# A change to a kernel

A Trainium2 kernel in raw Bass. Each change is traced through the code before it is run; then its result is given, and at the end why.

## The inputs

From the reference program:

~~~python
kernel_name = 'mk_perceiver_d2_seqx_r8_4eccc6'
~~~

The reference program's inputs, by name, type and shape:

~~~text
x: float32 [8, 32, 256]
ctx_2048: float32 [8, 512, 256]
mask_BxS2_bk0: bool [8, 512]
L0_attn_norm_w: float32 [256]
L0_attn_norm_b: float32 [256]
L0_attn_x_proj_w: float32 [256, 256]
L0_attn_dt_proj_w: float32 [256, 128]
L0_attn_dt_proj_b: float32 [256]
L0_attn_A_log: float32 [256, 64]
L0_attn_D_param: float32 [256]
L0_attn_out_proj_w: float32 [256, 256]
L0_ffn_gate_w: float32 [256, 64]
L0_ffn_bias: float32 [64]
L0_ffn_w_gate: float32 [64, 256, 96]
L0_ffn_w_up: float32 [64, 256, 96]
L0_ffn_w_down: float32 [64, 96, 256]
L0_ffn_ws_gate: float32 [256, 96]
L0_ffn_ws_up: float32 [256, 96]
L0_ffn_ws_down: float32 [96, 256]
L1_xattn_Wq: float32 [256, 256]
L1_xattn_bq: float32 [256]
L1_xattn_Wkv: float32 [256, 512]
L1_xattn_bkv: float32 [512]
L1_xattn_Wp: float32 [256, 256]
L1_xattn_bp: float32 [256]
L1_attn_W_in: float32 [1024, 256]
L1_attn_conv_w: float32 [512, 1, 4]
L1_attn_conv_b: float32 [512]
L1_attn_W_out: float32 [256, 512]
L1_attn_W_mlp1: float32 [1024, 256]
L1_attn_W_mlp2: float32 [256, 1024]
L1_ffn_gate_weight: float32 [16, 256]
L1_ffn_w_gate: float32 [16, 256, 176]
L1_ffn_w_up: float32 [16, 256, 176]
L1_ffn_w_down: float32 [16, 176, 256]
L1_ffn_ws_gate: float32 [256, 352]
L1_ffn_ws_up: float32 [256, 352]
L1_ffn_ws_down: float32 [352, 256]
~~~

## The kernel

This version passes the check below. Parts that the changes do not touch are left out, as marked.

~~~python
import concourse.bass as bass
from concourse import mybir
from contextlib import ExitStack
F32 = mybir.dt.float32
BF16 = mybir.dt.bfloat16
F16 = mybir.dt.float16
I16 = mybir.dt.int16
I32 = mybir.dt.int32
ALU = mybir.AluOpType
ACT = mybir.ActivationFunctionType
AX = mybir.AxisListType
ds = bass.ds
P = 128
B, L, D = 8, 32, 256
T = B * L
TC = T // P
KC = D // P
S = 512
NK = B * S
NKC = NK // P
LN_EPS = 1e-5
NEG = 1e30
ROUND = 12582912.0
N = 64
RANK = 128
K_PARTS = 3
KPS = 2
EARLY_PROJECTED = 5
FIRST_HALVES = ((0, 0), (0, 1), (1, 0), (1, 1), (2, 0))
SECOND_HALVES = ((2, 1), (3, 0), (3, 1), (4, 0), (4, 1))
E0, K0, F0 = 64, 6, 96
G0, KG0 = 8, 4
CAP0 = 2 * (T * K0 // E0)
SCALE0 = 2.5
E1, K1, F1 = 16, 4, 176
SHARED1 = 3
CHUNKS1 = SHARED1 + E1 * F1 // P
SLOT1 = 2 * KC * P + D
LOAD1 = 5
SLOT0 = 2 * KC * 4 * F0 + 4 * D
SHARED0 = 2 * KC * F0 + D
RMAX = bass.bass_isa.ReduceOp.absmax
H, HD = 16, 16
INNER = 512
CONV = 4
MLP = 4 * D
class Steps:
    def __init__(self, eng, sem):
        self.eng, self.sem, self.n = eng, sem, 0
    def __call__(self, ins):
        self.n += 1
        ins.then_inc(self.sem, 1)
        self.eng.wait_ge(self.sem, self.n)
class LayerNorm:
    def __init__(self, nc, sb, sem, name):
        self.nc = nc
        self.stats = sb(name + "_stats", [P, TC, 6], F32)
        self.mv = sb(name + "_mean_var", [P, TC, 2], F32)
        self.ve = sb(name + "_var_eps", [P, TC], F32)
        self.std = sb(name + "_std", [P, TC], F32)
        self.rstd = sb(name + "_rstd", [P, TC], F32)
        self.var_ready = sem(name + "_var_ready")
# ... lines 63 to 80 stand in the diff
            if each is not None:
                last.then_inc(each, 1)
        if each is not None:
            return
        if done is None:
# ... lines 86 to 91 stand in the diff
def transpose_tokens(nc, psum_bank, src, ident):
    out = psum_bank.rearrange("p (k t) -> p k t", k=KC)
    for t in range(TC):
        for k in range(KC):
            last = nc.tensor.transpose(out[:, k, t * P:(t + 1) * P], src[:, t, k * P:(k + 1) * P], ident[:, :])
    return last
def keep_warm(nc, g, bank, count, width=4):
    moving = g["onesb"][:, :].unsqueeze(1).to_broadcast([P, width, P])
    for _ in range(count):
        nc.tensor.matmul(bank[:, 0:width * P].rearrange("p (a b) -> p a b", a=width), g["identb"][:, :], moving,
                         start=True, stop=True)
def project_half(nc, g, out, ctxT, part):
    cols = slice(part * D, (part + 1) * D)
    for j in range(KPS):
        for k in range(KC):
            nc.tensor.matmul(out[:, j, :], ctxT[:, k, j * P:(j + 1) * P], g["wkv"][:, k, cols], start=(k == 0), stop=False)
        last = nc.tensor.matmul(out[:, j, :], g["onesb"][0:K_PARTS * 32, :], g["bias_rows"][:, cols], start=False, stop=True)
    return last
def early_half(nc, pe, g, n, bank, ctxT):
    part = (FIRST_HALVES + SECOND_HALVES)[n][1]
    if n >= 2:
        pe.wait_ge(g["early_read"], n - 1)
    project_half(nc, g, bank.rearrange("p (c n) -> p c n", n=D), ctxT, part).then_inc(g["early_psum"], 1)
def keep_half(nc, act, g, n, bank):
    m, part = (FIRST_HALVES + SECOND_HALVES)[n]
    if part == 0:
        dst = g["early_k"][m][:, :, :]
    elif m < 2:
        dst = g["early_v"][:, m * KPS:(m + 1) * KPS, :]
    else:
        dst = g["v"][:, m * KPS:(m + 1) * KPS, :]
    act.wait_ge(g["early_psum"], n + 1)
    nc.scalar.activation(dst, bank.rearrange("p (c n) -> p c n", n=D), ACT.Copy).then_inc(g["early_read"], 1)
def scope(nc):
    ctx = ExitStack()
    def sb(name, shape, dt=F32):
        return ctx.enter_context(nc.sbuf_tensor(name, shape, dt))
    def banks(name):
        return ctx.enter_context(nc.psum_tensor(name, [P, 8, 512], F32))
    def sem(name):
        return ctx.enter_context(nc.semaphore(name))
    return ctx, sb, banks, sem
def setup_stage(nc, d, g, sb, sem):
    g["x"] = sb("x_residual", [P, TC, D])
    g["ident"] = sb("ident", [P, P])
    g["identb"] = sb("ident_bf16", [P, P], BF16)
    g["ones"] = sb("ones", [P, P])
    g["onesb"] = sb("ones_bf16", [P, P], BF16)
    g["before"] = sb("before_bf16", [P, P], BF16)
    g["zeros"] = sb("zeros", [P, P])
    g["spare"] = sb("spare", [P, 10, KPS * D])
    g["early_k"] = [g["spare"][:, n, :].rearrange("p (c n) -> p c n", n=D) for n in range(3)]
    g["early_v"] = g["spare"][:, 3:5, :].rearrange("p m (c n) -> p (m c) n", n=D)
    g["wkv"] = g["spare"][:, 6:8, :]
    g["early_ctxT"] = [g["spare"][:, n, :].rearrange("p (k t) -> p k t", k=KC) for n in (8, 9)]
    g["bias_rows"] = sb("k_bias_rows", [K_PARTS * 32, 2 * D], BF16)
# ... lines 148 to 157 left out
def xattn0_stage(nc, d, g):
    ctx, sb, banks, sem = scope(nc)
    x, ident, identb = g["x"], g["ident"], g["identb"]
    with ctx:
# ... lines 162 to 175 left out
        ps = banks("a_psum")
# ... lines 177 to 199 left out
        g["spent"] = [chain, mask_in, xn_ready, xnT_psum, xnT_ready, scores_ready, max_ready, exp_ready, expT_psum,
                      expT_ready, read_ready, ln.var_ready, ln.std_ready, bkv_zero, bkv_in,
                      bias_part_ready] + ctxT_in + ctx_in + first_ctxT_in
        with nc.Block() as block:
            @block.sync
            def _(sp):
                sp.dma_start(x[:, :, :], d["x"].rearrange("(t p) c -> p t c", p=P)).then_inc(g["x_in"], 16)
                sp.dma_start(g["wkv"], d["wkv"]).then_inc(g["wkv_in"], 16)
                first, second = slice(0, KPS * P), slice(KPS * P, 3 * KPS * P)
                sp.dma_start(ctxT[:, :, first], d["ctxT"][:, :, first]).then_inc(first_ctxT_in[0], 16)
# ... lines 210 to 219 left out
            def _(pool):
                nc.gpsimd.memset(bkv[:, :], 0.0).then_inc(bkv_zero, 1)
                nc.gpsimd.memset(g["bias_rows"][:, :], 0.0).then_inc(bkv_zero, 1)
                for m in (ident, identb, g["zeros"]):
# ... lines 224 to 227 left out
                for m in (ident, identb):
# ... lines 229 to 234 left out
            def _(dve):
                step = Steps(dve, chain)
                dve.wait_ge(bkv_in, 16)
                for q in range(K_PARTS):
                    src = ([bkv] + bias_rest)[q]
                    nc.vector.tensor_copy(bias_part[q][:, :], src[:, :]).then_inc(bias_part_ready, 1)
                    if q < K_PARTS - 1:
                        dve.wait_ge(bias_part_ready, q + 1)
                        step(nc.vector.tensor_tensor(bias_rest[q][:, :], src[:, :], bias_part[q][:, :], ALU.subtract))
# ... lines 244 to 256 left out
                for t in range(TC):
                    dve.wait_ge(exp_ready, t + 1)
                    step(nc.vector.reciprocal(rden[:, t:t + 1], den[:, t:t + 1]))
# ... lines 260 to 264 left out
            def _(act):
# ... lines 266 to 272 left out
                def exps(t):
                    act.wait_ge(max_ready, t + 1)
                    nc.scalar.activation(ex[:, t, :], sc[:, t, :], ACT.Exp, bias=nmax[:, t:t + 1],
# ... lines 276 to 285 left out
                keep_half(nc, act, g, 1, early_banks[1])
                keep_half(nc, act, g, 2, early_banks[0])
                exps(0)
                keep_half(nc, act, g, 3, early_banks[1])
                keep_turned(0)
                exps(1)
                keep_half(nc, act, g, 4, early_banks[0])
                keep_turned(1)
            @block.tensor
            def _(pe):
                pe.wait_ge(consts, 9)
                pe.wait_ge(g["bias_ready"], K_PARTS)
                pe.wait_ge(g["wkv_in"], 16)
                def project_first(n):
                    m = FIRST_HALVES[n][0]
                    early_half(nc, pe, g, n, early_banks[n % 2], ctxT[:, :, m * KPS * P:(m + 1) * KPS * P])
                pe.wait_ge(first_ctxT_in[0], 16)
                project_first(0)
                pe.wait_ge(xn_ready, 1)
                transpose_tokens(nc, ps[:, 7, :], xn, ident).then_inc(xnT_psum, 1)
                project_first(1)
                pe.wait_ge(first_ctxT_in[1], 16)
                project_first(2)
                pe.wait_ge(xnT_ready, 1)
                for t in range(TC):
                    pe.wait_ge(ctxT_in[t], 16)
                    for j in range(B // TC):
                        b = t * (B // TC) + j
                        for k in range(KC):
                            last = nc.tensor.matmul(ps[j * L:(j + 1) * L, t, :], xnT[:, k, b * L:(b + 1) * L],
                                                    ctxT[:, k, b * S:(b + 1) * S], start=(k == 0), stop=(k == KC - 1))
                    last.then_inc(scores_ready, 1)
                    if t == 0:
                        project_first(3)
                for t in range(TC):
                    pe.wait_ge(exp_ready, t + 1)
                    for c in range(S // P):
                        last = nc.tensor.transpose(ps[:, 2 + t, c * P:(c + 1) * P], ex[:, t, c * P:(c + 1) * P],
                                                   ident[:, :])
                    last.then_inc(expT_psum, 1)
                    if t == 0:
                        project_first(4)
                for t in range(TC):
                    pe.wait_ge(expT_ready, t + 1)
                    pe.wait_ge(ctx_in[t], 16)
                    for j in range(B // TC):
                        b = t * (B // TC) + j
                        for c in range(S // P):
                            last = nc.tensor.matmul(ps[j * L:(j + 1) * L, 6 + t, 0:D], exT[:, t, c, j * L:(j + 1) * L],
                                                    ctxk[:, b * (S // P) + c, :], start=(c == 0), stop=(c == S // P - 1))
                    last.then_inc(read_ready, 1)
def scan_stage(nc, d, g):
    ctx, sb, banks, sem = scope(nc)
    x, ident = g["x"], g["ident"]
    DCH = D // P
# ... lines 341 to 349 stand in the diff
        outwT = sb("b_outwT", [P, KC, D])
        cols = sb("b_cols", [P, 4, DCH])
        A = sb("b_A", [P, DCH, N])
        z = sb("b_z", [P, TC, D])
        zn = sb("b_zn", [P, TC, D])
        znT = sb("b_znT", [P, KC, T])
        zDT = sb("b_zDT", [P, KC, T])
        drT = sb("b_drT", [P, T])
        dtT = sb("b_dtT", [P, DCH, T])
        dtxT = sb("b_dtxT", [P, DCH, T])
        dtx = sb("b_dtx", [P, TC, D])
        bc = sb("b_bc", [P, TC, 2 * N])
        cT = sb("b_cT", [N, T])
        bdiag = [sb(f"b_bdiag{t}", [P, N, P]) for t in range(TC)]
# ... lines 364 to 379 stand in the diff
        drT_ready = sem("b_drT_ready")
        bc_ready = sem("b_bc_ready")
        dt_psum = sem("b_dt_psum")
        cT_psum = sem("b_cT_psum")
        cT_ready = sem("b_cT_ready")
# ... lines 385 to 391 stand in the diff
        dtx_psum = sem("b_dtx_psum")
        dtx_ready = sem("b_dtx_ready")
        edges_ready = sem("b_edges_ready")
        A_ready = sem("b_A_ready")
        u_ready = sem("b_u_ready")
        dA_ready = sem("b_dA_ready")
        h_ready = sem("b_h_ready")
        hc_ready = sem("b_hc_ready")
        pair_ready = sem("b_pair_ready")
        pool_diag_ready = sem("b_pool_diag_ready")
        act_diag_ready = sem("b_act_diag_ready")
        y_added = sem("b_y_added")
        y_psum = sem("b_y_psum")
# ... lines 405 to 412 stand in the diff
        def tiles_of(body):
            for m in range(DCH * TILES):
                body(m // TILES, m % TILES, m, m % UN)
        def diagonals(t, lo, hi):
            axes = [P, hi - lo, P]
            return nc.gpsimd.tensor_tensor(bdiag[t][:, lo:hi, :], ident[:, :].unsqueeze(1).to_broadcast(axes),
                                           bc[:, t, lo:hi].unsqueeze(2).to_broadcast(axes), ALU.mult)
        with nc.Block() as block:
            @block.sync
            def _(sp):
                for dst, name in ((xpT, "xprojT"), (dtwT, "dtwT"), (cols, "cols0"), (A, "A_log"), (outwT, "outwT")):
                    sp.dma_start(dst[:], d[name]).then_inc(w_in, 16)
                for s in range(2):
                    sp.dma_start(g["early_ctxT"][s], context_cols(d, 2 + s)).then_inc(g["early_ctxT_in"][s], 16)
                sp.wait_ge(cT_ready, 1)
                sp.dma_start(d["c_scratch"], cT[:, :]).then_inc(cT_stored, 16)
                sp.wait_ge(cT_stored, 16)
                src = d["c_scratch"].rearrange("(g n) t -> g (n t)", n=NT)
                for q in range(4):
                    part = slice(q * TILES // 4, (q + 1) * TILES // 4)
                    sp.dma_start(cb[:, part, :], src[part, :].partition_broadcast(P)).then_inc(cb_in, 16)
                    sp.wait_ge(cb_in, 16 * (q + 1))
            @block.gpsimd
            def _(pool):
                for spent in spent_before:
                    pool.sem_clear(spent)
                for s in range(2):
                    edge = dA[s][:, :].rearrange("p (s t) -> p s t", t=L)[:, :, 0:1]
                    nc.gpsimd.memset(edge, 0.0).then_inc(edges_ready, 1)
                pool.wait_ge(bc_ready, 1)
                for lo in range(0, POOLED, CHUNK):
                    for t in range(TC):
                        diagonals(t, lo, lo + CHUNK).then_inc(pool_diag_ready, 1)
                def scale_by_c(c, n, m, s):
                    if c == 0:
                        pool.wait_ge(cb_in, n // (TILES // 4) * 16 + 16)
                    pool.wait_ge(h_ready, m + (UN + 1))
                    hv = h[s][:, :].rearrange("p (t n q) -> p t n q", t=TC, n=NT)
                    cv = cb[:, n:n + 1, :].rearrange("p o (n t q) -> p (o t) n q", t=TC, n=NT)
                    nc.gpsimd.tensor_tensor(hv, hv, cv, ALU.mult).then_inc(hc_ready, 1)
                tiles_of(scale_by_c)
# ... lines 454 to 494 stand in the diff
                    dve.wait_ge(u_ready, m + 1)
                    dve.wait_ge(dA_ready, m * NT + NT)
                    dve.wait_ge(y_added, m + 1)
                    nc.vector.tensor_tensor_scan(h[s][:, :], dA[s % 2][:, :], ps[:, 2 * (s % 2):2 * (s % 2) + 2, :]
                                                 .rearrange("p a b -> p (a b)"), 0.0, ALU.mult, ALU.add).then_inc(h_ready, 1)
                def pair(m, s):
                    dve.wait_ge(hc_ready, m + 1)
                    hv = h[s][:, :].rearrange("p (t n q) -> p t n q", t=TC, n=NT)
                    nc.vector.tensor_tensor(hv[:, :, 0:NT // 2], hv[:, :, 0:NT // 2], hv[:, :, NT // 2:NT],
                                            ALU.add).then_inc(pair_ready, 1)
                def scan_ahead(c, n, m, s):
                    if m + 1 < DCH * TILES:
                        scan(m + 1)
                    pair(m, s)
                scan(0)
                tiles_of(scan_ahead)
                dve.wait_ge(y_psum, DCH)
                nc.vector.tensor_copy(yT[:, DCH - 1, :], ps[:, 4 + DCH - 1, 0:T]).then_inc(yT_ready, 1)
                dve.wait_ge(out_psum, 1)
                step(nc.vector.tensor_tensor(x[:, :, :], x[:, :, :], ps[:, 6:8, 0:D], ALU.add))
            @block.scalar
            def _(act):
                astep = Steps(act, achain)
                lnA.scalar(act)
                lnB.scalar(act)
                act.wait_ge(w_in, 80)
                astep(nc.scalar.activation(A[:, :, :], A[:, :, :], ACT.Exp))
                astep(nc.scalar.activation(A[:, :, :], A[:, :, :], ACT.Copy, scale=-1.0))
                act.wait_ge(dt_psum, 1)
                for k in range(DCH):
                    astep(nc.scalar.activation(sp_l[:, k, :], ps[:, 4, k * T:(k + 1) * T], ACT.Abs,
# ... lines 526 to 546 stand in the diff
                        nc.scalar.activation(out[:, :, j, :, 1:L], src, ACT.Exp,
                                             scale=A[:, c, n * NT + j:n * NT + j + 1]).then_inc(dA_ready, 1)
                    for at in late[first + m * SPARE:first + (m + 1) * SPARE]:
                        diagonal(*at)
                    if m == TILES + UN:
                        act.wait_ge(y_psum, 1)
                        nc.scalar.activation(yT[:, 0, :], ps[:, 4, 0:T], ACT.Copy).then_inc(yT_ready, 1)
                tiles_of(decay)
# ... lines 555 to 565 stand in the diff
                for t in range(TC):
                    for k in range(KC):
                        last = nc.tensor.matmul(ps[:, 3, t * 2 * N:(t + 1) * 2 * N], znT[:, k, t * P:(t + 1) * P],
                                                xpT[:, k, RANK:D], start=(k == 0), stop=(k == KC - 1))
                last.then_inc(proj_psum, 1)
                pe.wait_ge(drT_ready, 1)
                for k in range(DCH):
                    last = nc.tensor.matmul(ps[:, 4, k * T:(k + 1) * T], dtwT[:, k * P:(k + 1) * P], drT[:, :],
                                            start=True, stop=True)
                last.then_inc(dt_psum, 1)
                pe.wait_ge(bc_ready, 1)
                for t in range(TC):
# ... lines 578 to 595 stand in the diff
                        pe.wait_ge(pool_diag_ready, (n * NT // CHUNK + 1) * TC)
                    elif c == 0:
                        pe.wait_ge(act_diag_ready, (n * NT + NT - POOLED) * TC)
                    for t in range(TC):
                        last = nc.tensor.matmul(ps[:, 2 * (s % 2) + t, :], dtx[:, t, c * P:(c + 1) * P],
                                                bdiag[t][:, n * NT:n * NT + NT, :], start=True, stop=True)
                    last.then_inc(u_ready, 1)
                def project(c):
                    pe.wait_ge(yT_ready, c + 1)
                    for t in range(TC):
                        last = nc.tensor.matmul(ps[:, 6 + t, 0:D], yT[:, c, t * P:(t + 1) * P], outwT[:, c, :],
                                                start=(c == 0), stop=(c == DCH - 1))
                    return last
                def sum_states(c, n, m, s):
                    if m + 2 < DCH * TILES:
                        pe.wait_ge(h_ready, m + (UN + 1))
                        drive(m + 2)
                    elif m + 2 == DCH * TILES:
                        project(0)
                    pe.wait_ge(pair_ready, m + 1)
                    hv = h[s][:, :].rearrange("p (t n q) -> p n t q", t=TC, n=NT)
                    for j in range(NT // 2):
                        last = nc.tensor.matmul(ps[:, 4 + c, 0:T], ident[:, :], hv[:, j], start=False, stop=False,
                                                skip_group_check=True)
                    last.then_inc(y_added, 1)
                    if n == TILES - 1:
                        nc.tensor.matmul(ps[:, 4 + c, 0:T], g["zeros"][:, :], zDT[:, c, :], start=False, stop=True,
                                         skip_group_check=True).then_inc(y_psum, 1)
                for m in range(2):
                    drive(m)
                tiles_of(sum_states)
                project(1).then_inc(out_psum, 1)
def route1_logits(nc, dve, step, r, sem_max):
    dve.wait_ge(r.logits_ready, 1)
    step(nc.vector.tensor_reduce(r.nmax[:, :], r.logits_psum, AX.X, ALU.max, negate=True))
    step(nc.vector.tensor_tensor(r.scores[:, :, :], r.logits_psum,
                                 r.nmax[:, :].unsqueeze(2).to_broadcast([P, TC, E1]), ALU.add))
    nc.vector.tensor_copy(r.logit[:, :, :], r.scores[:, :, :]).then_inc(sem_max, 1)
def route1(nc, dve, step, r, sem_exp):
    dve.wait_ge(sem_exp, 1)
    step(nc.vector.tensor_reduce(r.sum[:, :], r.scores[:, :, :], AX.X, ALU.add))
    step(nc.vector.reciprocal(r.sum[:, :], r.sum[:, :]))
    step(nc.vector.tensor_tensor(r.ext[:, :, 0:E1], r.scores[:, :, :],
                                 r.sum[:, :].unsqueeze(2).to_broadcast([P, TC, E1]), ALU.mult))
    for t in range(TC):
        step(nc.vector.max(r.top[:, t, :], r.ext[:, t, :]))
        step(nc.vector.match_replace(r.rep[:, t, :], r.top[:, t, :], r.ext[:, t, :], -1.0))
    step(nc.vector.tensor_tensor(r.sel[:, :, :], r.rep[:, :, 0:E1], r.ext[:, :, 0:E1], ALU.not_equal))
    nc.vector.tensor_tensor(r.w[:, :, :], r.sel[:, :, :], r.ext[:, :, 0:E1], ALU.mult).then_inc(r.w_ready, 1)
class Space:
    pass
GRP = 4
NGRP = E0 // GRP
PAIRS = GRP // 2
SLOTS = GRP * CAP0
# ... lines 651 to 660 left out
def route0(nc, step, r, sem_sel):
    step(nc.vector.tensor_tensor(r.ext[:, :, 0:E0], r.scores[:, :, :],
                                 r.bias[:, :].unsqueeze(1).to_broadcast([P, TC, E0]), ALU.add))
# ... lines 664 to 683 left out
def weigh0(nc, step, r, sem_w):
    step(nc.vector.tensor_tensor(r.w[:, :, :], r.sel[:, :, :], r.scores[:, :, :], ALU.mult))
    step(nc.vector.tensor_reduce(r.sum[:, :], r.w[:, :, :], AX.X, ALU.add))
    step(nc.vector.reciprocal(r.sum[:, :], r.sum[:, :]))
# ... lines 688 to 690 left out
def split_weights(nc, dve, w, parts, rests, part_ready, rest_ready):
    for q in range(K_PARTS):
# ... lines 693 to 696 left out
        if q < K_PARTS - 1:
            dve.wait_ge(part_ready, q + 1)
            nc.vector.tensor_tensor(rests[q], src, parts[q], ALU.subtract).then_inc(rest_ready, 1)
BACKS = 5
def moe0_stage(nc, d, g):
    ctx, sb, banks, new_sem = scope(nc)
    g["spent_late"] = []
    def sem(name):
        g["spent_late"].append(new_sem(name))
        return g["spent_late"][-1]
    x, ident = g["x"], g["ident"]
    XT, GU, AT, ST, OUT, ACC = range(6)
    with ctx:
# ... lines 710 to 740 left out
        r.bias = sb("c_bias", [P, E0])
# ... lines 742 to 753 left out
        ps = banks("c_psum")
# ... lines 755 to 760 left out
        out_psum = ps[:, OUT, :].rearrange("p (q c) -> p q c", q=PAIRS)
# ... lines 762 to 809 left out
        with nc.Block() as block:
            @block.sync
            def _(sp):
                sp.dma_start(gate_w[:, :, :], d["gatec"]).then_inc(small_in, 16)
                sp.dma_start(r.bias[:, :], d["bias0"]).then_inc(small_in, 16)
# ... lines 815 to 825 left out
            def _(pool):
# ... lines 827 to 836 left out
                nc.gpsimd.tensor_tensor(xr[:, :, :], xn[:, :, :], xp[0][:, :, :], ALU.subtract).then_inc(rest_ready, 1)
                pool.wait_ge(part_ready, 2)
                pool.wait_ge(rest_ready, 1)
                nc.gpsimd.tensor_tensor(xp[2][:, :, :], xr[:, :, :], xp[1][:, :, :], ALU.subtract).then_inc(part_ready, 1)
                for spent in g["spent"]:
                    pool.sem_clear(spent)
                pool.wait_ge(g["early_read"], len(FIRST_HALVES))
                nc.gpsimd.tensor_copy(g["v"][:, 0:2 * KPS, :], g["early_v"]).then_inc(g["early_v_copied"], 1)
                def split_out2(grp):
                    s = grp % 2
                    pool.wait_ge(out1_ready, grp + 1)
                    nc.gpsimd.tensor_tensor(out[s][:, 2], out_rest[s][:, :, :], out[s][:, 1], ALU.subtract).then_inc(out2_ready, 1)
                for it in range(NGRP + 4):
# ... lines 850 to 852 left out
                    if at == 0 and 0 <= m < EARLY_PROJECTED:
                        pool.wait_ge(part0_ready, m + 1)
                        pool.wait_ge(kq_ready, m + 1)
                        nc.gpsimd.tensor_tensor(rest[m % 2][:, :, :], g["early_k"][m][:, :, :], g["early_parts"][m][:, 0],
                                                ALU.subtract).then_inc(krest_ready, 1)
                    if at == 1 and 0 <= m < EARLY_PROJECTED:
                        pool.wait_ge(part1_ready, m + 1)
                        pool.wait_ge(krest_ready, m + 1)
                        nc.gpsimd.tensor_tensor(g["early_parts"][m][:, 2], rest[m % 2][:, :, :], g["early_parts"][m][:, 1],
                                                ALU.subtract).then_inc(g["early_split"], 1)
                pool.wait_ge(g["early_split"], EARLY_PROJECTED)
            @block.vector
            def _(dve):
# ... lines 866 to 875 left out
                def choose(grp):
                    if grp >= 3:
                        dve.wait_ge(back_done, grp - 2)
                    for t in range(TC):
                        last = nc.vector.tensor_tensor(
                            pick[grp % 3][:, t, :, 0:CAP0], slot[:, :].unsqueeze(1).to_broadcast([P, GRP, CAP0]),
                            r.pos[:, t, grp * GRP:(grp + 1) * GRP].unsqueeze(2).to_broadcast([P, GRP, CAP0]), ALU.is_equal)
# ... lines 883 to 900 left out
                def split_out(grp):
# ... lines 902 to 905 left out
                    nc.vector.tensor_tensor(out_rest[s][:, :, :], out_psum, out[s][:, 0], ALU.subtract).then_inc(out_rest_ready, 1)
                def quantize_keys(m, at):
# ... lines 908 to 910 left out
                    if at == 0:
# ... lines 912 to 914 left out
                        step(nc.vector.reciprocal(rscale[:, :], scale[:, :]))
# ... lines 916 to 919 left out
                def values_max(q):
                    cols = slice(q * D // 4, (q + 1) * D // 4)
                    dve.wait_ge(g["early_v_copied"], 1)
                    step(nc.vector.tensor_reduce(g["vam"][:, cols], g["v"][:, 0:EARLY_PROJECTED * KPS, cols]
# ... lines 924 to 952 left out
            def _(act):
# ... lines 954 to 989 left out
                def split_out0(grp):
# ... lines 991 to 993 left out
                    nc.scalar.activation(out[grp % 2][:, 0], out_psum, ACT.Copy).then_inc(out0_ready, 1)
# ... lines 995 to 1024 left out
            def _(pe):
# ... lines 1026 to 1036 left out
                transpose_tokens(nc, ps[:, OUT, :], xn, ident).then_inc(xnT_done, 1)
# ... lines 1038 to 1064 left out
                    last = nc.tensor.matmul(count_psum[:, t, :], g["before"][:, :], r.selb[:, t, :], start=(t == 0), stop=True)
# ... lines 1066 to 1068 left out
                def turn_shared():
                    pe.wait_ge(shared_a_ready, 1)
                    for t in range(TC):
                        last = nc.tensor.transpose(at_psum[:, t, :], shared_a[:, t, :], ident[:, :])
# ... lines 1073 to 1102 left out
                def turn(grp):
# ... lines 1104 to 1108 left out
                    for q in range(PAIRS):
                        last = nc.tensor.transpose(at_psum[:, q, :], a[grp % 2][:, q, :], ident[:, :])
# ... lines 1111 to 1128 left out
                def down(grp):
# ... lines 1130 to 1133 left out
                    for q in range(PAIRS):
                        for h in range(2):
                            last = nc.tensor.matmul(out_psum[h * HALF:(h + 1) * HALF, q, :],
# ... lines 1137 to 1167 left out
def moe1_stage(nc, d, g):
    ctx, sb, banks, sem = scope(nc)
    x, ident, identb = g["x"], g["ident"], g["identb"]
    PARTS = K_PARTS * 32
    LAG = 2
    with ctx:
# ... lines 1174 to 1193 left out
        ps = banks("f_psum")
# ... lines 1195 to 1222 left out
        with nc.Block() as block:
# ... lines 1224 to 1231 left out
            def _(dve):
# ... lines 1233 to 1247 left out
                def split_weights():
                    for q in range(K_PARTS):
# ... lines 1250 to 1256 left out
                        if q < K_PARTS - 1:
                            dve.wait_ge(wpart_ready, q + 1)
                            nc.vector.tensor_tensor(wrest[q][:, :, :], src, own, ALU.subtract).then_inc(wrest_ready, 1)
# ... lines 1260 to 1291 left out
            def _(pe):
                keep_warm(nc, g, ps[:, 7, :], 14)
                pe.wait_ge(xn_ready, 1)
                transpose_tokens(nc, ps[:, 6, :], xn, ident).then_inc(xnT_psum, 1)
# ... lines 1296 to 1390 left out
def load_keys(queue, d, dst, done, head, cols, rows=range(len(PRODUCTS))):
    parts = d["kT_scratch"].rearrange("(q c) n -> q c n", q=K_PARTS)
    for j in rows:
        queue.dma_start(dst[j:QROWS:len(PRODUCTS), cols], parts[PRODUCTS[j][1], head * HD:(head + 1) * HD, cols])\
# ... lines 1395 to 1419 left out
def kv_stage(nc, d, g):
    ctx, sb, banks, sem = scope(nc)
    x, ident, identb = g["x"], g["ident"], g["identb"]
# ... lines 1423 to 1425 left out
    with ctx:
# ... lines 1427 to 1445 left out
        ps = banks("k_psum")
# ... lines 1447 to 1495 left out
        with nc.Block() as block:
# ... lines 1497 to 1512 left out
            def _(dve):
# ... lines 1514 to 1517 left out
                def quantize_keys(m):
# ... lines 1519 to 1526 left out
                    step(nc.vector.reciprocal(rs[:, :], sc[:, :]))
# ... lines 1528 to 1538 left out
                def queries(i):
# ... lines 1540 to 1543 left out
                    if i == 4:
                        step(nc.vector.reciprocal(q_rs[:, :], q_sc[:, :]))
# ... lines 1546 to 1569 left out
                nc.vector.tensor_tensor(rest[s][:, :, :], kq[s][:, :, :], part[:, 0], ALU.subtract).then_inc(rest_ready, 1)
# ... lines 1571 to 1573 left out
                nc.vector.tensor_tensor(part[:, 2], rest[s][:, :, :], part[:, 1], ALU.subtract).then_inc(part2_ready, 1)
# ... lines 1575 to 1578 left out
            def _(pool):
                for m in range(FIRST, LAST):
                    s, part, i = m % 2, parts[m % PART_SLOTS], m - FIRST
                    pool.wait_ge(part0_ready, nth(m))
                    nc.gpsimd.tensor_tensor(rest[s][:, :, :], kq[s][:, :, :], part[:, 0], ALU.subtract).then_inc(rest_ready, 1)
                    pool.wait_ge(part1_ready, nth(m))
                    pool.wait_ge(rest_ready, nth(m))
                    nc.gpsimd.tensor_tensor(part[:, 2], rest[s][:, :, :], part[:, 1], ALU.subtract).then_inc(part2_ready, 1)
                    if i in (QUERY_PARTS[0] + 1, QUERY_PARTS[1] + 1):
# ... lines 1588 to 1591 left out
                        nc.gpsimd.tensor_tensor(by_head(qr[q]), by_head(([qq] + qr)[q]), query_cols(q)[:, :, :, 0],
                                                ALU.subtract).then_inc(q_rest_ready, 1)
# ... lines 1594 to 1647 left out
            def _(pe):
# ... lines 1649 to 1672 left out
                for i in range(STEPS - FIRST):
                    keys(FIRST + i)
                    if i == 0:
                        pe.wait_ge(xn_ready, 1)
                        transpose_tokens(nc, ps[:, 6, :], xn, ident).then_inc(xnT_psum, 1)
# ... lines 1678 to 1696 left out
                keep_warm(nc, g, ps[:, 2, :], 3)
# ... lines 1698 to 1700 left out
def xattn1_stage(nc, d, g):
    ctx, sb, banks, sem = scope(nc)
    x, ident, identb = g["x"], g["ident"], g["identb"]
    QT = 4
# ... lines 1705 to 1717 left out
    with ctx:
        wp = sb("d_wp", [P, KC, D])
        bp = sb("d_bp", [P, D])
        spent = g["spare"][:, :, :].rearrange("p s f -> p (s f)")
# ... lines 1722 to 1730 left out
        e = [sb(f"d_e{j}", [P, QUARTER])[:, :] for j in range(4)] \
            + [spent[:, j * QUARTER:(j + 1) * QUARTER] for j in range(4)]
# ... lines 1733 to 1744 left out
        ps = banks("d_psum")
# ... lines 1746 to 1772 left out
        z_ready = sem("d_z_ready")
# ... lines 1774 to 1778 left out
        out_psum = sem("d_out_psum")
# ... lines 1780 to 1794 left out
        with nc.Block() as block:
# ... lines 1796 to 1823 left out
            def _(pool):
# ... lines 1825 to 1827 left out
                def scale_values(m, s):
                    cols = slice(m * HD, (m + 1) * HD)
# ... lines 1830 to 1833 left out
                    nc.gpsimd.tensor_tensor(vhf[s][:, :, :], g["v"][:, :, cols],
                                            rsv[:, cols].unsqueeze(1).to_broadcast([P, NKC, HD]), ALU.mult).then_inc(vhf_ready, 1)
# ... lines 1836 to 1855 left out
            def _(dve):
# ... lines 1857 to 1860 left out
                def value_scale():
                    dve.wait_ge(vall_ready, 1)
                    step(nc.vector.tensor_scalar(sv[:, :], vall[:, :], 1.0 / 127.0, 1e-8, ALU.mult, ALU.max))
                    nc.vector.reciprocal(rsv[:, :], sv[:, :]).then_inc(rsv_ready, 1)
# ... lines 1865 to 1884 left out
                def round_values(m):
# ... lines 1886 to 1889 left out
                    nc.vector.tensor_scalar(vh[s][:, :, :], vhf[s][:, :, :], ROUND, ROUND, ALU.add, ALU.subtract)\
# ... lines 1891 to 1894 left out
                def round_last():
                    dve.wait_ge(mb_ready, H * TC)
                    nc.vector.tensor_tensor(dm[:, :, :, :], mb[:, :, :, QT - 1:QT].to_broadcast([P, TC, H, QT]), nm[:, :, :, :],
                                            ALU.subtract).then_inc(dm_ready, 1)
# ... lines 1899 to 1904 left out
                def sum_up():
# ... lines 1906 to 1908 left out
                    step(nc.vector.reciprocal(rz[:, :, :], rz[:, :, :]))
# ... lines 1910 to 1935 left out
                dve.wait_ge(out_psum, 1)
                step(nc.vector.tensor_tensor(x[:, :, :], x[:, :, :], ps[:, 1:1 + TC, 0:D], ALU.add))
            @block.scalar
            def _(act):
# ... lines 1940 to 1949 left out
                def exps(m, j):
# ... lines 1951 to 1954 left out
                    nc.scalar.activation(e[j].unsqueeze(1), quarter(m, j).unsqueeze(1), ACT.Exp, bias=nm[:, t, m:m + 1, f],
                                         accum_out=zp[:, t, m:m + 1, f]).then_inc(e_ready, 1)
                    if f == QT - 1:
                        act.wait_ge(mb_ready, m * TC + (t + 1))
                        nc.scalar.activation(lift[t][:, :].unsqueeze(1), nm[:, t, m:m + 1, :], ACT.Exp, scale=-1.0,
                                             bias=mb[:, t, m:m + 1, QT - 1]).then_inc(lift_ready, 1)
                def copy_odd(m, j):
# ... lines 1962 to 1965 left out
                    nc.scalar.activation(pT[1 - m % 2][:, t, f * CPQ:(f + 1) * CPQ, :].rearrange("p c q -> p (c q)"),
                                         turn_tile(m, j), ACT.Copy, bias=-HALF_ULP_ONE).then_inc(odd_copied, 1)
                def round_last():
# ... lines 1969 to 1972 left out
                    nc.scalar.activation(tile_of(r, j).unsqueeze(1), e[j].unsqueeze(1), ACT.Copy, bias=HALF_ULP_ONE,
# ... lines 1974 to 1993 left out
            def _(pe):
# ... lines 1995 to 2069 left out
                def turn_out(k):
                    pe.wait_ge(o_scaled, k + 1)
                    for t in range(TC):
                        last = nc.tensor.transpose(ps[:, 3 * k, t * P:(t + 1) * P], o[:, t, k * P:(k + 1) * P], ident[:, :])
# ... lines 2074 to 2085 left out
                project(1).then_inc(out_psum, 1)
def rms_norm(nc, dve, step, out, in_, ss, root_ready, count, done):
    dve.wait_ge(root_ready, count)
    step(nc.vector.tensor_scalar(ss[:, :, 1], ss[:, :, 1], 1e-12, None, ALU.max))
    step(nc.vector.reciprocal(ss[:, :, 1], ss[:, :, 1]))
    step(nc.vector.tensor_scalar(ss[:, :, 1], ss[:, :, 1], D ** 0.5, None, ALU.mult))
    nc.vector.tensor_tensor(out[:, :, :], in_[:, :, :], ss[:, :, 1:2].to_broadcast([P, TC, D]), ALU.mult).then_inc(done, 1)
def conv_stage(nc, d, g):
    ctx, sb, banks, sem = scope(nc)
    x, ident = g["x"], g["ident"]
    EC = INNER // P
    MC = MLP // P
    with ctx:
# ... lines 2099 to 2115 left out
        ps = banks("e_psum")
# ... lines 2117 to 2130 left out
        out_psum = sem("e_out_psum")
# ... lines 2132 to 2136 left out
        with nc.Block() as block:
# ... lines 2138 to 2145 left out
            def _(pool):
                for spent in g["spent_late"]:
                    pool.sem_clear(spent)
            @block.vector
            def _(dve):
# ... lines 2151 to 2177 left out
                dve.wait_ge(out_psum, 1)
# ... lines 2179 to 2227 left out
            def _(pe):
                keep_warm(nc, g, ps[:, 5, :], 19)
                pe.wait_ge(hn_ready, 1)
                transpose_tokens(nc, ps[:, 6, :], hn, ident).then_inc(hT_psum, 1)
                keep_warm(nc, g, ps[:, 5, :], 3)
# ... lines 2233 to 2239 left out
                keep_warm(nc, g, ps[:, 5, :], 3)
# ... lines 2241 to 2246 left out
                last.then_inc(out_psum, 1)
                keep_warm(nc, g, ps[:, 6, :], 12)
                pe.wait_ge(hn_ready, 2)
                transpose_tokens(nc, ps[:, 7, :], hn, ident).then_inc(hT_psum, 1)
                keep_warm(nc, g, ps[:, 6, :], 3)
# ... lines 2252 to 2265 left out
    ctx, sb, banks, sem = scope(nc)
# ... lines 2267 to 2274 left out
    ctx, sb, banks, sem = scope(nc)
# ... lines 2276 to 2362 left out
~~~

## The check

Each version is built for the chip and then run in the instruction-level simulator with its race detector on. The run must end, and the outputs must be finite and agree with the reference within bounds. A version can fail by a data race, a semaphore race, a deadlock, NaN or inf, wrong values, a read of memory that it has not written, or a refusal by the build. The simulator fills memory that was never written with NaN and refuses most reads of bytes that still belong to an earlier tile.

## Change 1, to the kernel above

~~~diff
--- before.py
+++ after.py
@@ -63,18 +63,8 @@
         self.std_ready = sem(name + "_std_ready")
     def vector(self, dve, step, out, in_, done=None, each=None):
         nc = self.nc
-        for t in range(TC):
-            last = nc.vector.bn_stats(self.stats[:, t, :], in_[:, t, :])
-        step(last)
-        for t in range(TC):
-            last = nc.vector.bn_aggr(self.mv[:, t, :], self.stats[:, t, :])
-        step(last)
-        nc.vector.tensor_scalar(self.ve[:, :], self.mv[:, :, 1], LN_EPS, None, ALU.add).then_inc(self.var_ready, 1)
-        dve.wait_ge(self.std_ready, 1)
-        step(nc.vector.reciprocal(self.rstd[:, :], self.std[:, :]))
-        step(nc.vector.scalar_tensor_tensor(self.std[:, :], self.ve[:, :], -0.5, self.rstd[:, :], ALU.mult, ALU.mult))
-        step(nc.vector.tensor_tensor(self.std[:, :], self.std[:, :], self.rstd[:, :], ALU.mult))
-        step(nc.vector.scalar_tensor_tensor(self.rstd[:, :], self.std[:, :], 1.5, self.rstd[:, :], ALU.add, ALU.mult))
+        self.moments(step, in_)
+        self.inverse(dve, step, self.mv[:, :, 1])
         for t in range(TC):
             last = nc.vector.tensor_scalar(out[:, t, :], in_[:, t, :], self.mv[:, t, 0:1], self.rstd[:, t:t + 1],
                                            ALU.subtract, ALU.mult)
@@ -86,6 +76,22 @@
             step(last)
         else:
             last.then_inc(done, 1)
+    def moments(self, step, in_):
+        nc = self.nc
+        for t in range(TC):
+            last = nc.vector.bn_stats(self.stats[:, t, :], in_[:, t, :])
+        step(last)
+        for t in range(TC):
+            last = nc.vector.bn_aggr(self.mv[:, t, :], self.stats[:, t, :])
+        step(last)
+    def inverse(self, dve, step, var):
+        nc = self.nc
+        nc.vector.tensor_scalar(self.ve[:, :], var, LN_EPS, None, ALU.add).then_inc(self.var_ready, 1)
+        dve.wait_ge(self.std_ready, 1)
+        step(nc.vector.reciprocal(self.rstd[:, :], self.std[:, :]))
+        step(nc.vector.scalar_tensor_tensor(self.std[:, :], self.ve[:, :], -0.5, self.rstd[:, :], ALU.mult, ALU.mult))
+        step(nc.vector.tensor_tensor(self.std[:, :], self.std[:, :], self.rstd[:, :], ALU.mult))
+        step(nc.vector.scalar_tensor_tensor(self.rstd[:, :], self.std[:, :], 1.5, self.rstd[:, :], ALU.add, ALU.mult))
     def scalar(self, act):
         act.wait_ge(self.var_ready, 1)
         self.nc.scalar.activation(self.std[:, :], self.ve[:, :], ACT.Sqrt).then_inc(self.std_ready, 1)
@@ -341,9 +347,9 @@
     NT = 4
     TILES = N // NT
     UN = 4
-    CHUNK = 2 * NT
-    POOLED = 10 * NT
-    SPARE = 3
+    CHUNK = NT
+    POOLED = 7 * NT
+    SPARE = 4
     with ctx:
         xpT = sb("b_xprojT", [P, KC, D])
         dtwT = sb("b_dtwT", [P, D])
@@ -364,16 +370,20 @@
         cb = sb("b_cb", [P, TILES, TC * NT * P])
         dA = [sb(f"b_dA{s}", [P, TC * NT * P]) for s in range(2)]
         h = [sb(f"b_h{s}", [P, TC * NT * P]) for s in range(UN)]
-        sp_relu, sp_z, sp_r, sp_q = (h[s][:, q * DCH * T:(q + 1) * DCH * T].rearrange("p (c t) -> p c t", c=DCH)
-                                     for s in range(2) for q in range(2))
+        sp_relu, sp_lost, sp_half, sp_q, sp_d, sp_e = (h[q // 2][:, q % 2 * DCH * T:(q % 2 + 1) * DCH * T].rearrange("p (c t) -> p c t", c=DCH)
+                                              for q in range(6))
         yT = sb("b_yT", [P, DCH, T])
         ps = banks("b_psum")
-        sp_e, sp_l, sp_u, sp_d = (ps[:, b, :].rearrange("p (c t) -> p c t", c=DCH) for b in range(4))
+        sp_l = ps[:, 1, :].rearrange("p (c t) -> p c t", c=DCH)
+        var_z = sb("b_var_z", [P, TC])
+        scale_zn = sb("b_scale_zn", [P, TC])
         lnA, lnB = LayerNorm(nc, sb, sem, "b_lnA"), LayerNorm(nc, sb, sem, "b_lnB")
         chain = sem("b_dve_chain")
         achain = sem("b_act_chain")
         w_in = sem("b_w_in")
         zn_ready = sem("b_zn_ready")
+        z_ready = sem("b_z_ready")
+        znT_psum = sem("b_znT_psum")
         zT_psum = sem("b_zT_psum")
         znT_ready = sem("b_znT_ready")
         proj_psum = sem("b_proj_psum")
@@ -385,7 +395,6 @@
         cT_stored = sem("b_cT_stored")
         cb_in = sem("b_cb_in")
         spe_ready = sem("b_spe_ready")
-        spu_ready = sem("b_spu_ready")
         spl_ready = sem("b_spl_ready")
         dt_ready = sem("b_dt_ready")
         dtxT_ready = sem("b_dtxT_ready")
@@ -405,8 +414,8 @@
         yT_ready = sem("b_yT_ready")
         out_psum = sem("b_out_psum")
         spent_before = g["spent"]
-        g["spent"] = [zn_ready, zT_psum, znT_ready, proj_psum, drT_ready, bc_ready, dt_psum, cT_psum, cT_ready, spe_ready,
-                      spu_ready, spl_ready, dt_ready, dtxT_ready, dtx_psum, dtx_ready, yT_ready, y_psum, out_psum,
+        g["spent"] = [zn_ready, z_ready, znT_psum, zT_psum, znT_ready, proj_psum, drT_ready, bc_ready, dt_psum, cT_psum, cT_ready, spe_ready,
+                      spl_ready, dt_ready, dtxT_ready, dtx_psum, dtx_ready, yT_ready, y_psum, out_psum,
                       y_added, pair_ready, hc_ready, h_ready, dA_ready, u_ready, A_ready,
                       pool_diag_ready, act_diag_ready, edges_ready, chain, achain, w_in,
                       cT_stored, cb_in, lnA.var_ready, lnA.std_ready, lnB.var_ready, lnB.std_ready]
@@ -454,41 +463,49 @@
             @block.vector
             def _(dve):
                 step = Steps(dve, chain)
-                lnA.vector(dve, step, z, x)
-                lnB.vector(dve, step, zn, z)
-                nc.vector.tensor_copy(lnA.std[:, :], lnB.rstd[:, :]).then_inc(zn_ready, 1)
+                lnA.moments(step, x)
+                lnA.inverse(dve, step, lnA.mv[:, :, 1])
+                step(nc.vector.tensor_tensor(var_z[:, :], lnA.mv[:, :, 1], lnA.rstd[:, :], ALU.mult))
+                step(nc.vector.tensor_tensor(var_z[:, :], var_z[:, :], lnA.rstd[:, :], ALU.mult))
+                lnB.inverse(dve, step, var_z[:, :])
+                step(nc.vector.tensor_tensor(scale_zn[:, :], lnA.rstd[:, :], lnB.rstd[:, :], ALU.mult))
+                for out, by, ready in ((zn, scale_zn, zn_ready), (z, lnA.rstd, z_ready)):
+                    for t in range(TC):
+                        nc.vector.tensor_scalar(out[:, t, :], x[:, t, :], lnA.mv[:, t, 0:1], by[:, t:t + 1], ALU.subtract,
+                                                ALU.mult).then_inc(ready, 1)
                 dve.wait_ge(w_in, 80)
+                dve.wait_ge(znT_psum, 1)
+                for k in range(KC):
+                    nc.vector.tensor_scalar(znT[:, k, :], ps[:, 0, k * T:(k + 1) * T], cols[:, 0, k:k + 1],
+                                            cols[:, 1, k:k + 1], ALU.mult, ALU.add).then_inc(znT_ready, 1)
                 dve.wait_ge(zT_psum, 1)
                 for k in range(KC):
-                    step(nc.vector.tensor_scalar(znT[:, k, :], ps[:, 0, k * T:(k + 1) * T], cols[:, 0, k:k + 1],
-                                                 cols[:, 1, k:k + 1], ALU.mult, ALU.add))
                     step(nc.vector.tensor_scalar(zDT[:, k, :], ps[:, 1, k * T:(k + 1) * T], cols[:, 3, k:k + 1],
                                                  None, ALU.mult))
-                nc.vector.tensor_copy(lnA.std[:, :], lnB.rstd[:, :]).then_inc(znT_ready, 1)
                 dve.wait_ge(proj_psum, 1)
                 nc.vector.tensor_copy(drT[:, :], ps[:, 2, 0:T]).then_inc(drT_ready, 1)
                 nc.vector.tensor_copy(bc[:, :, :], ps[:, 3, 0:T].rearrange("p (t n) -> p t n", t=TC)).then_inc(bc_ready, 1)
                 dve.wait_ge(cT_psum, 1)
                 nc.vector.tensor_copy(cT[:, :], ps[0:N, 5, 0:T]).then_inc(cT_ready, 1)
                 dve.wait_ge(spe_ready, DCH)
-                nc.vector.tensor_scalar(sp_u, sp_e, 1.0, None, ALU.add).then_inc(spu_ready, 1)
                 step(nc.vector.tensor_scalar(sp_d, sp_e, 1.0, 1.0, ALU.add, ALU.subtract))
-                step(nc.vector.tensor_scalar(sp_z, sp_d, 0.0, None, ALU.is_equal))
-                step(nc.vector.tensor_tensor(sp_d, sp_d, sp_z, ALU.add))
-                step(nc.vector.reciprocal(sp_r, sp_d))
+                step(nc.vector.tensor_tensor(sp_lost, sp_e, sp_d, ALU.subtract))
+                step(nc.vector.scalar_tensor_tensor(sp_half, sp_d, -0.5, sp_lost, ALU.mult, ALU.mult))
+                step(nc.vector.tensor_tensor(sp_q, sp_lost, sp_half, ALU.add))
                 for k in range(DCH):
                     step(nc.vector.tensor_scalar(sp_relu[:, k, :], ps[:, 4, k * T:(k + 1) * T], cols[:, 2, k:k + 1], 0.0,
                                                  ALU.add, ALU.max))
+                step(nc.vector.tensor_tensor(sp_relu, sp_relu, sp_q, ALU.add))
                 dve.wait_ge(spl_ready, 1)
-                step(nc.vector.tensor_tensor(sp_d, sp_l, sp_r, ALU.mult))
-                step(nc.vector.tensor_tensor(sp_q, sp_d, sp_z, ALU.add))
-                step(nc.vector.tensor_tensor(sp_d, sp_e, sp_q, ALU.mult))
-                nc.vector.tensor_tensor(dtT[:, :, :], sp_d, sp_relu, ALU.add).then_inc(dt_ready, 1)
+                nc.vector.tensor_tensor(dtT[:, :, :], sp_l, sp_relu, ALU.add).then_inc(dt_ready, 1)
                 dve.wait_ge(dt_ready, 1)
-                nc.vector.tensor_tensor(dtxT[:, :, :], dtT[:, :, :], znT[:, :, :], ALU.mult).then_inc(dtxT_ready, 1)
-                dve.wait_ge(dtx_psum, 1)
-                nc.vector.tensor_copy(dtx[:, :, :], ps[:, 6, :].rearrange("p (t c) -> p t c", t=TC)).then_inc(dtx_ready, 1)
-                dve.wait_ge(dtx_ready, 1)
+                for c in range(DCH):
+                    nc.vector.tensor_tensor(dtxT[:, c, :], dtT[:, c, :], znT[:, c, :], ALU.mult).then_inc(dtxT_ready, 1)
+                for c in range(DCH):
+                    dve.wait_ge(dtx_psum, c + 1)
+                    nc.vector.tensor_copy(dtx[:, :, c * P:(c + 1) * P], ps[:, 6 + c, 0:T].rearrange("p (t c) -> p t c", t=TC))\
+                      .then_inc(dtx_ready, 1)
+                dve.wait_ge(dtx_ready, DCH)
                 nc.vector.tensor_copy(lnA.std[:, :], lnB.rstd[:, :]).then_inc(h_ready, UN)
                 def scan(m):
                     s = m % UN
@@ -526,21 +543,22 @@
                                                bias=cols[:, 2, k:k + 1]))
                 for k in range(DCH):
                     nc.scalar.activation(sp_e[:, k, :], sp_l[:, k, :], ACT.Exp, scale=-1.0).then_inc(spe_ready, 1)
-                act.wait_ge(spu_ready, 1)
-                nc.scalar.activation(sp_l, sp_u, ACT.Ln).then_inc(spl_ready, 1)
+                act.wait_ge(spe_ready, DCH)
+                nc.scalar.activation(sp_l, sp_e, ACT.Ln, bias=1.0).then_inc(spl_ready, 1)
                 act.preload_act_table(ACT.Exp)
                 act.wait_ge(bc_ready, 1)
                 late = [(n, t) for n in range(POOLED, N) for t in range(TC)]
                 def diagonal(n, t):
                     nc.scalar.activation(bdiag[t][:, n:n + 1, :], ident[:, :].unsqueeze(1), ACT.Copy,
                                          scale=bc[:, t, n:n + 1]).then_inc(act_diag_ready, 1)
-                first = 2 * TC * NT
+                first = 20
                 for n, t in late[:first]:
                     diagonal(n, t)
                 act.wait_ge(dt_ready, 1)
                 act.wait_ge(edges_ready, 2)
                 def decay(c, n, m, s):
-                    act.wait_ge(h_ready, m + (UN - 1))
+                    if m >= 2:
+                        act.wait_ge(h_ready, m + (UN - 1))
                     out = dA[s % 2][:, :].rearrange("p (t n b l) -> p t n b l", t=TC, n=NT, l=L)
                     src = dtT[:, c, :].rearrange("p (t b l) -> p t b l", t=TC, l=L)[:, :, :, 1:L]
                     for j in range(NT):
@@ -555,11 +573,11 @@
             @block.tensor
             def _(pe):
                 keep_warm(nc, g, ps[:, 7, :], 18)
-                pe.wait_ge(zn_ready, 1)
-                transpose_tokens(nc, ps[:, 0, :], zn, ident)
+                pe.wait_ge(zn_ready, TC)
+                transpose_tokens(nc, ps[:, 0, :], zn, ident).then_inc(znT_psum, 1)
+                pe.wait_ge(z_ready, TC)
                 transpose_tokens(nc, ps[:, 1, :], z, ident).then_inc(zT_psum, 1)
-                keep_warm(nc, g, ps[:, 7, :], 13)
-                pe.wait_ge(znT_ready, 1)
+                pe.wait_ge(znT_ready, KC)
                 pe.wait_ge(w_in, 80)
                 for k in range(KC):
                     nc.tensor.matmul(ps[:, 2, 0:T], xpT[:, k, 0:RANK], znT[:, k, :], start=(k == 0), stop=(k == KC - 1))
@@ -578,18 +596,17 @@
                     last = nc.tensor.transpose(ps[0:N, 5, t * P:(t + 1) * P], bc[:, t, N:2 * N], ident[:, :])
                 last.then_inc(cT_psum, 1)
                 pe.wait_ge(spl_ready, 1)
-                keep_warm(nc, g, ps[:, 7, :], 20)
-                pe.wait_ge(dtxT_ready, 1)
-                for t in range(TC):
-                    for k in range(DCH):
-                        last = nc.tensor.transpose(ps[:, 6, t * D + k * P:t * D + (k + 1) * P],
-                                                   dtxT[:, k, t * P:(t + 1) * P], ident[:, :])
-                last.then_inc(dtx_psum, 1)
+                keep_warm(nc, g, ps[:, 7, :], 12)
+                for c in range(DCH):
+                    pe.wait_ge(dtxT_ready, c + 1)
+                    for t in range(TC):
+                        last = nc.tensor.transpose(ps[:, 6 + c, t * P:(t + 1) * P], dtxT[:, c, t * P:(t + 1) * P], ident[:, :])
+                    last.then_inc(dtx_psum, 1)
                 for c in range(DCH):
                     last = nc.tensor.matmul(ps[:, 4 + c, 0:T], ident[:, :], zDT[:, c, :], start=True, stop=False,
                                             skip_group_check=True)
                 last.then_inc(y_added, UN)
-                pe.wait_ge(dtx_ready, 1)
+                pe.wait_ge(dtx_ready, DCH)
                 def drive(m):
                     c, n, s = m // TILES, m % TILES, m % UN
                     if c == 0 and n * NT < POOLED:
~~~

### Trace

1. Hunks, in order.
- `LayerNorm.vector` is split into `moments` and `inverse(…, var)`, with the same instructions.
- `CHUNK` 8→4, `POOLED` 40→28, `SPARE` 3→4.
- Softplus scratch: six views over `h[0..2]`; only `sp_l` stays in PSUM, bank 1. `var_z` and `scale_zn` are new.
- Semaphores: `z_ready` and `znT_psum` added, `spu_ready` removed; the spent list follows.
- Vector: fused double layernorm; `znT` before `zDT`; new softplus tail; `dtxT` and `dtx` per channel chunk.
- Scalar: `Ln` with `bias=1.0`, `first = 20`, no `h_ready` wait for m<2.
- Tensor: separate `znT_psum`/`zT_psum`; warm-up counts; `dtx` transposes go to banks 6 and 7.

2. Layernorm values. z = (x−mean)·rstdA has mean near 0 and variance var·rstdA². `var_z` is multiplied by `lnA.rstd` twice, which gives that. `scale_zn` = rstdA·rstdB. The loop writes `zn` with `scale_zn` and `z` with `lnA.rstd`, matching the transposes into banks 0 and 1. Only rounding changes, together with dropping a mean of z that is about zero.

3. Layernorm order. Every producer of `var_z`, `lnA.rstd`, `lnB.rstd` and `scale_zn` is inside `step`, so each is complete before its reader. `lnA.mv` is stepped in `moments`. `lnB.inverse` increments `lnB.var_ready`, and `lnB.scalar(act)` answers with `lnB.std_ready`; `lnA` uses its own pair. `lnB.stats` and `lnB.mv` are never read now, so no unwritten bytes are consumed.

4. zn/z handoff. Each gets TC=2 increments; the Tensor queue waits `zn_ready, TC` and `z_ready, TC`. Bank 0 is read after `znT_psum` while bank 1 is being transposed: different banks. Was `w_in, 80` kept before `cols`? Yes, it stands before both `znT` and `zDT`.

5. `znT` is no longer stepped, and `dtxT` later reads it on the same engine. A Vector read after write is not safe by the per-op DRAIN, so a wait or an explicit drain is needed; here there is a semaphore chain: `znT_ready` 2 → the matmuls → `proj_psum` → `dve.wait_ge(proj_psum, 1)`. That is a completion chain back to the Vector queue, long before `dtxT`.

6. Can Scalar overwrite bank 1 while `zDT` reads it? `znT_ready` now rises before `zDT`, so the Tensor queue may run projections into banks 2 and 3 meanwhile. Scalar writes `sp_l` after `dt_psum`, which follows `drT_ready`, which the Vector engine issues after both stepped `zDT` instructions. Ordered.

7. Softplus views. T=256, DCH=2, so each view is 512 of the 1024 columns: `sp_relu` h0a, `sp_lost` h0b, `sp_half` h1a, `sp_q` h1b, `sp_d` h2a, `sp_e` h2b. All six are disjoint. First writers: Scalar writes `sp_e`; Vector writes the others before reading them.

8. Softplus sync. Scalar runs two `Exp` (read `sp_l`, write `sp_e`), then `act.wait_ge(spe_ready, DCH)` on its own increments. That covers both the `sp_e` read and the `sp_l` overwrite by `Ln`. Vector waits `spe_ready, DCH` as well, and reads `sp_e` in SBUF concurrently: read against read. While `Ln` writes bank 1, Vector reads only bank 4 and the Tensor queue at most uses bank 5. The final add waits `spl_ready`. It has one PSUM input, within the limit of one PSUM tensor input that the Trainium skill gives under "PSUM — Partial Sum Buffer".

9. Softplus math. d = fl(1+e)−1, lost = e−d; log1p(e) ≈ ln(1+d) + lost/(1+d). The code adds lost − 0.5·d·lost, and 1−0.5d meets 1/(1+d) at d=0 and d=1. Since |lost| is about 6e-8 or below, the error is negligible. When e is tiny, d=0, `Ln` gives 0 and q=e. `Ln` takes fma(e,1,1), one rounding, the same value as fl(1+e). Is a float bias of 1.0 accepted for `Ln`? The affine allows an immediate or a pointer operand; how the builder supplies a constant of 1.0 is not printed. That remains a small risk.

10. `dtx`. `dtxT_ready` gets two in-order increments, waits 1 and 2. Transposes of chunk c land in `ps[:, 6 + c, t*P…]`, and the copy views `0:T` as (t c) into `dtx[:, :, c*P:(c+1)*P]`: token rows by 128 channels, correct. Vector reads bank 6 while Tensor writes bank 7. `keep_warm` uses bank 7 on the same Tensor queue before the transpose, and matmuls finish in program order; nobody else reads bank 7 then. `dtx_psum` 1 and 2 cannot deadlock, since Tensor needs only `dtxT_ready`, issued earlier.

11. Reuse after it. `zDT` matmuls overwrite banks 4 and 5 after `dtxT_ready`; the `sp_relu` reads were stepped, and `cT` was copied earlier in the same in-order queue. Drives overwrite banks 0–3 after `dtx_ready, DCH`; the `sp_l` read ended at `dt_ready`, waited before `dtxT`. Scans overwrite h0–h2 after all softplus reads: Scalar's read of `sp_e` ended at `spl_ready`.

12. Pool diagonals. lo = 0,4,…,24: 7 chunks × 2 = 14 increments. Drive n=0 needs 2, n=3 needs 8, n=6 needs 14. Exactly met, and each covers columns n*4 to n*4+3. n=7 goes to Scalar.

13. Scalar diagonals. `late` has 36×2=72 entries; 20 first, then 4 per decay, so the remaining 52 finish at m=12. Drive n=7 needs 8, n=8 16, n=9 24 (decay 0 suffices), n=12 needs 48 (decay 6), n=15 needs 72 (decay 12). Decay 12 waits `h_ready` 15, i.e. scan 10 complete. Does it depend on drive 15? No. No cycle; the c=1 drives come after n=15's full wait.

14. Decay without wait. m=0 and 1 write `dA[0]` and `dA[1]` for the first time, after `dt_ready` and `edges_ready, 2`. `dA` aliases nothing in the printed views. m=2 waits 5; the seed is 4 and scan 0 makes 5, so `dA[0]` is free. m=3 waits 6, scan 1. The seed increment itself follows `dtx_ready`.

15. Clearing. Both new semaphores are in `g["spent"]`, and `spu_ready` is gone from list and uses alike. Space grows by two [P, 2] fp32 tiles.

16. Weighing. No unordered access, count mismatch or bad value was found. The riskiest new accesses are Scalar's early decays into `dA`, closed by separate first-use buffers and `if m >= 2`, and the unstepped `znT`, closed by `proj_psum`. Residual doubts are the builder's treatment of `bias=1.0` and rounding drift reaching later routing. The forecast is a pass.

Verdict before the run: it passes the check (chance of passing: 87 in 100).

### Result

The version passed the check. It also gave the right result on a Trainium2 chip.

## Why change 1 passed

A near version failed with a data race:

~~~text
PsumBankConflict: PSUM bank conflict (core 0): Activation READ(b_psum) and the earlier DVE READ(b_psum) both use PSUM bank 0, partitions 0-31, and nothing orders them: the earlier instruction is DVE instruction #60 and engine Activation is only synchronized with DVE instructions through #57.
[cut]
~~~

From that version to this one:

~~~diff
--- before.py
+++ after.py
@@ -371,9 +371,9 @@
         dA = [sb(f"b_dA{s}", [P, TC * NT * P]) for s in range(2)]
         h = [sb(f"b_h{s}", [P, TC * NT * P]) for s in range(UN)]
-        sp_relu, sp_lost, sp_half, sp_q, sp_d = (h[q // 2][:, q % 2 * DCH * T:(q % 2 + 1) * DCH * T].rearrange("p (c t) -> p c t", c=DCH)
-                                              for q in range(5))
+        sp_relu, sp_lost, sp_half, sp_q, sp_d, sp_e = (h[q // 2][:, q % 2 * DCH * T:(q % 2 + 1) * DCH * T].rearrange("p (c t) -> p c t", c=DCH)
+                                              for q in range(6))
         yT = sb("b_yT", [P, DCH, T])
         ps = banks("b_psum")
-        sp_e, sp_l = (ps[:, b, :].rearrange("p (c t) -> p c t", c=DCH) for b in range(2))
+        sp_l = ps[:, 1, :].rearrange("p (c t) -> p c t", c=DCH)
         var_z = sb("b_var_z", [P, TC])
         scale_zn = sb("b_scale_zn", [P, TC])
~~~

The easiest place to break is the pair of readers of `sp_e` after the two `Exp` instructions. Scalar runs `nc.scalar.activation(sp_l, sp_e, ACT.Ln, bias=1.0)` after `act.wait_ge(spe_ready, DCH)`. Vector passes `dve.wait_ge(spe_ready, DCH)` and reads `sp_e` for `sp_d` and `sp_lost`. With `spu_ready` gone, nothing orders these readers.

In the near version, `sp_e, sp_l = (ps[:, b, :]...for b in range(2))` put `sp_e` in PSUM bank 0. Its message reports an Activation read and an earlier DVE read of bank 0, unordered. The likely pair is `Ln` against the `sp_d` or `sp_lost` instruction; the message does not say which one is #60.

The deciding rule is in the message and the Trainium skill's "PSUM — Partial Sum Buffer": two engines may not access one bank and quadrant together, reads against reads included. Here the sixth view, `for q in range(6)`, places `sp_e` in the second half of `h[2]`, in SBUF, where concurrent reads are harmless. `sp_l` stays alone in bank 1; Vector reads it only after `dve.wait_ge(spl_ready, 1)`. Scans write `h[2]` only after `dt_ready`, which follows both readers.

The trace in hindsight. The forecast was right. Step 8 decided it: it placed `sp_e` in SBUF and called the overlap "read against read"; step 7 supplied the disjoint views.
False in step 8: "Vector reads only bank 4". During `Ln`, Vector may still be copying `bc` from bank 3 or `cT` from bank 5, since Scalar waits only `dt_psum` and its own `spe_ready`. Those banks also differ from bank 1, so the conclusion stands.
The recounted diagonal totals hold: 14 by Pool, 72 by Scalar, the last at m=12, with `h_ready` 15 meaning scan 10. The result settles the doubts in steps 9 and 16: the build accepted `bias=1.0`, and rounding drift stayed within bounds. Step 9 left the builder's handling of that constant open, unprinted.

To carry over. When a change removes a handoff so that Scalar and Vector both read one scratch view on the same semaphore, check whether the view lies in PSUM: two unordered reads of one bank and quadrant already conflict, while in SBUF they do not.
